# A change to a kernel

A Trainium2 kernel in raw Bass. Each change is traced through the code before it is run; then its result is given, and at the end why.

## The inputs

The reference program's inputs, by name, type and shape:

~~~text
L0_attn_x: float32 [8, 512, 128]
L0_attn_ln_w: float32 [128]
L0_attn_ln_b: float32 [128]
L0_attn_in_proj_w: float32 [772, 128]
L0_attn_conv_w: float32 [512, 4]
L0_attn_conv_b: float32 [512]
L0_attn_dt_bias: float32 [4]
L0_attn_A_log: float32 [4]
L0_attn_D: float32 [4]
L0_attn_norm_w: float32 [256]
L0_attn_out_proj_w: float32 [128, 256]
L0_ffn_w_gate: float32 [352, 128]
L0_ffn_w_up: float32 [352, 128]
L0_ffn_w_down: float32 [128, 352]
L1_attn_w_attn: float32 [384, 128]
L1_attn_b_attn: float32 [384]
L1_attn_w_proj: float32 [128, 128]
L1_attn_b_proj: float32 [128]
L1_ffn_wqkv: float32 [2, 128, 1536]
L1_ffn_q_scale: float32 [2, 64]
L1_ffn_k_scale: float32 [2, 64]
L1_ffn_wo: float32 [2, 512, 128]
L1_ffn_ln_g: float32 [2, 128]
L1_ffn_ln_b: float32 [2, 128]
L1_ffn_w1: float32 [2, 128, 682]
L1_ffn_b1: float32 [2, 682]
L1_ffn_w2: float32 [2, 341, 128]
L1_ffn_b2: float32 [2, 128]
~~~

## The kernel

This version passes the check below. Parts that the changes do not touch are left out, as marked.

~~~python
import numpy as np
from contextlib import ExitStack
import concourse.bass as bass
from concourse import mybir
F32 = mybir.dt.float32
BF16 = mybir.dt.bfloat16
U32 = mybir.dt.uint32
ALU = mybir.AluOpType
ACT = mybir.ActivationFunctionType
AX = mybir.AxisListType
P = 128
B, L, D = 8, 512, 128
TL = L // P
NT = B * TL
# ... lines 15 to 21 left out
DEPTH, H2, HD2, WIN = 2, 8, 64, 64
INNER = H2 * HD2
HID = 341
class Signal:
    def __init__(self, sem, per, depth=1):
        self.sem, self.per, self.depth = sem, per, depth
    def done(self, i, k=0, back=0):
        return i * self.per + ((self.depth - back) * self.per + k + 1)
def start(eng, *signals):
    for s in signals:
        eng.sem_inc(s.sem, s.per * s.depth)
def need(eng, s, i, k=0):
    eng.wait_ge(s.sem, s.done(i, k))
def free(eng, s, i, k=0, back=1):
    eng.wait_ge(s.sem, s.done(i, k, back))
def hold(eng, held):
    eng.sem_inc(held, 1)
# ... lines 39 to 42 left out
def mamba_phase(nc, sb, sem, g, w):
    X, MV, R, C, banks = g["X"], g["MV"], g["R"], g["consts"], g["banks"]
# ... lines 45 to 55 left out
    HT = sb("a_ht", [P, L])
# ... lines 57 to 81 left out
    S = lambda name, per: Signal(sem("a_" + name), per)
    held, ln_here = sem("a_held"), S("ln_here", 3)
    u_ready, x_u, h_ready = S("u_ready", TL), S("x_u", TL), S("h_ready", TL)
    ht_ps, ht_ready = S("ht_ps", TL), S("ht_ready", 1)
# ... lines 86 to 98 left out
    with nc.Block() as block:
        @block.vector
        def _(v):
# ... lines 102 to 112 left out
            with v.Fori(0, B) as i:
# ... lines 114 to 117 left out
                for t in range(TL):
                    j = i * TL + t
                    free(v, ht_ps, i, t)
                    v.tensor_scalar(H[:, t, :], tile2(X, j), LN[:, 0, t:t + 1], LN[:, 2, t:t + 1],
                                    ALU.subtract, ALU.mult).then_inc(h_ready.sem, 1)
                    free(v, x_u, i, t)
                    v.tensor_scalar(U[:, t, :], tile2(X, j), LN[:, 0, t:t + 1], LN[:, 1, t:t + 1],
                                    ALU.subtract, ALU.mult).then_inc(u_ready.sem, 1)
# ... lines 126 to 214 left out
        def _(p):
# ... lines 216 to 226 left out
            with p.Fori(0, B) as i:
# ... lines 228 to 251 left out
        def _(a):
            start(a, ht_ready, tap0, conv_th, z_th, sp_exp, e_ready, ex_ready, xt_ready, sq, yt_ready)
# ... lines 254 to 256 left out
            with a.Fori(0, B) as i:
                need(a, ht_ps, i, TL - 1)
                free(a, z_ps, i, TL - 1)
                a.activation(HT[:], banks[:, 4, :], ACT.Identity, bias=ln_b, scale=ln_w).then_inc(ht_ready.sem, 1)
                for b in range(4):
                    need(a, proj, i, b)
                    free(a, xc_ready, i, b)
                    a.activation(YH[:, b, :], banks[:, b, :], ACT.Identity, bias=conv_b[:, b:b + 1],
# ... lines 265 to 274 left out
                for t in range(TL):
# ... lines 276 to 286 left out
                    a.activation(XT[:, t, :], banks[:, 4 if t % 2 == 0 else 7, 0:3 * P],
                                 ACT.Identity).then_inc(xt_ready.sem, 1)
                for t in range(TL):
# ... lines 290 to 295 left out
                    a.activation(YT[:, t, :], banks[:, t % 2, 0:DI], ACT.Identity).then_inc(yt_ready.sem, 1)
        @block.tensor
        def _(pe):
            start(pe, ht_ps, proj, z_ps, seg_ps, misc_ps, xt_ps, y_ps, st_ps, yt_ps, out_ps)
            pe.wait_ge(setup, 5)
            with pe.Fori(0, B) as i:
# ... lines 302 to 305 left out
                need(pe, ht_ready, i)
                for b in range(4):
# ... lines 308 to 311 left out
                    pe.matmul(banks[:, b, :], WIN_[:, NZ + b * P:NZ + (b + 1) * P], HT[:]).then_inc(proj.sem, 1)
                for t in range(TL):
# ... lines 314 to 317 left out
                    pe.matmul(banks[:, 5 + t % 2, 0:NZ], HT[:, t * P:(t + 1) * P],
                              WIN_[:, 0:NZ]).then_inc(z_ps.sem, 1)
                for t in range(TL):
# ... lines 321 to 340 left out
                    elif t == 1:
# ... lines 342 to 384 left out
def fp4_ffn_phase(nc, sb, sem, g, w):
    X, MV, R, C, banks = g["X"], g["MV"], g["R"], g["consts"], g["banks"]
# ... lines 387 to 402 left out
    HT = sb("b_ht", [P, TL, 3 * P])
# ... lines 404 to 406 left out
    S = lambda name, per: Signal(sem("b_" + name), per)
# ... lines 408 to 414 left out
    ht_ps, ht_ready, y_ps, x_out = S("ht_ps", TL), S("ht", TL), S("y_ps", TL), S("x_out", TL)
    with nc.Block() as block:
        @block.vector
        def _(v):
            start(v, ln_here, v_ready, x_max, x_rec, x_e, x_round, g_silu, h_ready, h_max, h_rec, h_e, h_round, x_out)
            with ExitStack() as scratch:
# ... lines 421 to 438 left out
                v.tensor_tensor(wn, wn, wm, ALU.subtract).then_inc(wq, 1)
                v.wait_ge(wq, 9)
                v.tensor_tensor(blocks(raw), blocks(wn), bc(ws[:, 2, :], BLK), ALU.mult).then_inc(wq, 1)
            with v.Fori(0, B) as i:
# ... lines 443 to 446 left out
                for t in range(TL):
                    v.tensor_scalar(V[:, t * P:(t + 1) * P], tile2(X, i * TL + t), LN[:, 0, t:t + 1],
                                    LN[:, 1, t:t + 1], ALU.subtract, ALU.mult).then_inc(v_ready.sem, 1)
# ... lines 450 to 465 left out
                v.scalar_tensor_tensor(XW[:, 4, :], XW[:, 2, :], MAGIC, XW[:, 3, :], ALU.add, ALU.subtract,
# ... lines 467 to 488 left out
                for t in range(TL):
# ... lines 490 to 493 left out
                    v.scalar_tensor_tensor(HW[:, t, 3, :], HW[:, t, 2, :], MAGIC, HW[:, t, 3, :], ALU.add,
                                           ALU.subtract, reverse1=True).then_inc(h_round.sem, 1)
# ... lines 496 to 500 left out
        def _(p):
            start(p, x_scale, x_n, x_q, h_scale, h_n, h_q)
            with p.Fori(0, B) as i:
# ... lines 504 to 531 left out
        def _(a):
            start(a, x_r, xt_ready, g_th, h_r, ht_ready)
            a.preload_act_table(ACT.Exp)
            for half in range(2):
                a.wait_ge(wt_ps, half + 1)
                a.activation(WGU[:, half * FF0:(half + 1) * FF0], banks[:, half, 0:FF0],
                             ACT.Identity).then_inc(wt_ready, 1)
            a.wait_ge(wt_ps, 3)
            for k in range(3):
                a.activation(WD[0:KD[k], k, :], banks[0:KD[k], 2, k * P:(k + 1) * P],
                             ACT.Identity).then_inc(wt_ready, 1)
            with a.Fori(0, B) as i:
# ... lines 544 to 548 left out
                a.activation(XT[:], banks[:, 4, :], ACT.Identity).then_inc(xt_ready.sem, 1)
# ... lines 550 to 558 left out
                for t in range(TL):
                    need(a, ht_ps, i, t)
                    free(a, y_ps, i, t)
                    a.activation(HT[:, t, :], banks[:, 5 + t % 2, 0:3 * P], ACT.Identity).then_inc(ht_ready.sem, 1)
        @block.tensor
        def _(pe):
# ... lines 565 to 577 left out
            with pe.Fori(0, B) as i:
# ... lines 579 to 590 left out
                for t in range(TL):
                    need(pe, h_q, i, t)
                    need(pe, ht_ready, i, t - 2) if t >= 2 else free(pe, ht_ready, i, t + 2)
# ... lines 594 to 597 left out
                for t in range(TL):
                    need(pe, ht_ready, i, t)
                    need(pe, x_out, i, t - 1) if t else free(pe, x_out, i, TL - 1)
                    for k in range(3):
                        last = pe.matmul(banks[:, 7, 0:D], HT[0:KD[k], t, k * P:(k + 1) * P], WD[0:KD[k], k, :],
# ... lines 603 to 613 left out
def attention_phase(nc, sb, sem, g, w):
    X, MV, R, C, banks = g["X"], g["MV"], g["R"], g["consts"], g["banks"]
# ... lines 616 to 626 left out
    VA = [sb(f"c_va{n}", [P, TL, H1, HD1 + 1]) for n in range(2)]
    MX = sb("c_mx", [P, H1, TL])
# ... lines 629 to 638 left out
    S = lambda name, per: Signal(sem("c_" + name), per, 2)
    ln_here, v_ready, vt_ps, vt_ready = S("ln", 2), S("v", TL), S("vt_ps", TL), S("vt", 1)
    qk_ps, va_ps, qk_ready, va_ready = S("qk_ps", 2), S("va_ps", 1), S("qk", 2), S("va", 1)
# ... lines 642 to 644 left out
    s_ps, max_ready, mt_ps, mh_ready, ml_ready = (S("s_ps", 3 * H1), S("max", 3 * H1), S("mt_ps", 4), S("mh", 4),
# ... lines 646 to 648 left out
    rd_ready, on_ready, ot_ps, ot_ready = S("rd", 1), S("on", 1), S("ot_ps", TL), S("ot", 1)
# ... lines 650 to 652 left out
    with nc.Block() as block:
        @block.vector
        def _(v):
            start(v, ln_here, v_ready, part_r, va_ready, max_ready, ml_ready, o_ready, rd_ready, on_ready, x_out)
            for n in range(2):
                v.memset(QS[n][:], 0.0).then_inc(set_v, 1)
                v.memset(KS[n][:], 0.0).then_inc(set_v, 1)
                v.memset(VA[n][:], 1.0).then_inc(set_v, 1)
            v.tensor_scalar(VEC[:, 0:1], VEC[:, 0:1], HD1 ** -0.5, None, ALU.mult).then_inc(set_v, 1)
            v.wait_ge(set_v, 7)
            def normalise(i):
# ... lines 664 to 667 left out
                for t in range(TL):
                    v.tensor_scalar(V[:, t * P:(t + 1) * P], tile2(X, i * TL + t), LN[:, 0, t:t + 1],
                                    LN[:, 1, t:t + 1], ALU.subtract, ALU.mult).then_inc(v_ready.sem, 1)
            def value_copy(i, n):
                need(v, va_ps, i)
                free(v, o_ps, i, H1 - 1, back=2)
                v.tensor_copy(VA[n][:, :, :, 0:HD1],
                              banks[:, 0, :].rearrange("p (t h d) -> p t h d", t=TL, h=H1)).then_inc(va_ready.sem, 1)
            def split(i):
                need(v, part_a, i, 0)
                free(v, part_a, i, 1)
                v.tensor_tensor(REST[:], QK[:], PART[:, 0, :, :], ALU.subtract).then_inc(part_r.sem, 1)
            def split_again(i):
                need(v, part_a, i, 1)
                v.tensor_tensor(PART[:, 2, :, :], REST[:], PART[:, 1, :, :], ALU.subtract).then_inc(part_r.sem, 1)
            def maxima(i, h):
                free(v, mt_ps, i, h // 4)
                for b in range(3):
                    need(v, s_ps, i, 3 * h + b)
                    for t in HB[b]:
                        at = Q_AT[t] - 512 * b
                        last = v.tensor_reduce(MX[:, h, t:t + 1], banks[:, b, at:at + (t + 1) * P], AX.X, ALU.max)
                    last.then_inc(max_ready.sem, 1)
            def low_part(i, q):
                need(v, mh_ready, i, q)
                v.scalar_tensor_tensor(ML[:, q, :], banks[0:H1, 7, 0:P], -1.0, MH[:, q, :], ALU.mult,
                                       ALU.subtract).then_inc(ml_ready.sem, 1)
            def take_out(i, h):
                need(v, o_ps, i, h)
                free(v, on_ready, i)
                v.tensor_copy(O[:, :, h, :], banks[:, 6, 0:TL * (HD1 + 1)].rearrange("p (t d) -> p t d", t=TL))\
                    .then_inc(o_ready.sem, 1)
            def divide(i):
# ... lines 701 to 707 left out
                last.then_inc(on_ready.sem, 1)
# ... lines 709 to 712 left out
            def sequence(i, n, more):
                for s in range(H1 + LAG + 2):
# ... lines 715 to 721 left out
                    if more and s == 2:
                        normalise(i + 1)
                    if more and s == 9:
                        value_copy(i + 1, 1 - n)
                    if more and s == 10:
                        split(i + 1)
                    if more and s == 12:
# ... lines 729 to 734 left out
            with v.Fori(0, B // 2 - 1) as ii:
                for n in range(2):
                    sequence(ii * 2 + n, n, True)
            sequence(B - 2, 0, True)
            sequence(B - 1, 1, False)
        @block.scalar
        def _(a):
# ... lines 742 to 744 left out
            def turned(i):
                need(a, vt_ps, i, TL - 1)
                free(a, va_ps, i)
                a.activation(VT[:], banks[:, 0, :], ACT.Identity).then_inc(vt_ready.sem, 1)
            def parts(i):
                free(a, part_r, i, 1)
                for n in range(2):
                    need(a, qk_ps, i, n)
                    a.activation(QK[:, n, :], banks[:, 1 + n, :], ACT.Identity, bias=VEC[:, n:n + 1],
# ... lines 754 to 756 left out
                a.activation(PART[:, 0, :, :], QK[:], ACT.Identity).then_inc(part_a.sem, 1)
            def second_part(i):
                need(a, part_r, i, 0)
                a.activation(PART[:, 1, :, :], REST[:], ACT.Identity).then_inc(part_a.sem, 1)
# ... lines 761 to 769 left out
            def high_part(i, q):
                need(a, mt_ps, i, q)
                a.wait_ge(m_row[q].sem, i * 32 + 64)
                a.activation(MH[:, q, :], banks[0:H1, 7, 0:P], ACT.Identity, scale=-1.0).then_inc(mh_ready.sem, 1)
            def sequence(i, more):
                for s in range(H1 + LAG + 2):
# ... lines 776 to 779 left out
                    if more and s == 5:
                        turned(i + 1)
                    if more and s == 9:
                        parts(i + 1)
                    if more and s == 11:
                        second_part(i + 1)
                need(a, ot_ps, i, TL - 1)
                a.activation(OT[:], banks[:, 3, :], ACT.Identity).then_inc(ot_ready.sem, 1)
# ... lines 788 to 790 left out
            with a.Fori(0, B // 2 - 1) as ii:
                for n in range(2):
                    sequence(ii * 2 + n, True)
            sequence(B - 2, True)
            sequence(B - 1, False)
        @block.sync
        def _(sp):
# ... lines 798 to 805 left out
            def stack(i, n):
# ... lines 807 to 810 left out
                for j, (qp, kp) in enumerate(PAIRS):
                    rows = slice(HD1 * j, HD1 * (j + 1))
                    for dst, part, c in ((QS[n], qp, 0), (KS[n], kp, 1)):
                        sp.dma_start(dst[rows, :, :], spill[n][part, c].rearrange("(h d) t -> d h t", d=HD1))\
# ... lines 815 to 823 left out
            def sequence(i, n, more):
                for q in range(4):
                    max_row(i, q, n)
                    if more and q == 2:
                        stack(i + 1, 1 - n)
            stack(0, 0)
            with sp.Fori(0, B // 2 - 1) as ii:
                for n in range(2):
                    sequence(ii * 2 + n, n, True)
            sequence(B - 2, 0, True)
            sequence(B - 1, 1, False)
# ... lines 835 to 839 left out
        def _(pe):
            start(pe, vt_ps, qk_ps, va_ps, s_ps, mt_ps, t_ps, o_ps, ot_ps, y_ps)
            pe.wait_ge(set_d, 32)
            def turn(i):
                free(pe, va_ready, i)
# ... lines 845 to 847 left out
            def project(i):
# ... lines 849 to 856 left out
            def scores(i, n, h):
                for b in range(3):
                    need(pe, max_ready, i, 3 * (h - 1) + b) if h else free(pe, max_ready, i, 3 * (H1 - 1) + b)
# ... lines 860 to 866 left out
                    last.then_inc(s_ps.sem, 1)
            def turn_max(i, q):
                need(pe, max_ready, i, 12 * q + 11)
                need(pe, ml_ready, i, q - 1) if q else free(pe, ml_ready, i, 3)
                pe.transpose(banks[0:H1, 7, 0:P], MX[:, 4 * q:4 * q + 4, :].rearrange("p h t -> p (h t)"),
                             ident).then_inc(mt_ps.sem, 1)
# ... lines 873 to 883 left out
            def values(i, n, h):
                need(pe, p_ready, i, 3 * h + 2)
                need(pe, o_ready, i, h - 1) if h else free(pe, o_ready, i, H1 - 1)
                for qt in range(TL):
                    for kt in range(qt + 1):
                        at = K_AT[kt] + (qt - kt) * P
                        last = pe.matmul(banks[:, 6, qt * (HD1 + 1):(qt + 1) * (HD1 + 1)], PT[h % 2][:, at:at + P],
                                         VA[n][:, kt, h, :], start=kt == 0, stop=kt == qt)
                last.then_inc(o_ps.sem, 1)
            def sequence(i, n, more):
                need(pe, va_ready, i)
                need(pe, stacked, i, stacked.per - 1)
                for s in range(H1 + LAG + 2):
                    if s < H1:
                        scores(i, n, s)
                    if s >= 4 and s % 4 == 0 and s // 4 <= 4:
                        turn_max(i, s // 4 - 1)
# ... lines 901 to 904 left out
                    if more and s == 5:
                        need(pe, max_ready, i, 3 * s)
                        turn(i + 1)
                        need(pe, vt_ready, i + 1)
                    if more and s == 9:
                        need(pe, max_ready, i, 3 * s + 2)
                        project(i + 1)
                        need(pe, qk_ready, i + 1, 1)
                        need(pe, va_ready, i + 1)
                need(pe, on_ready, i)
# ... lines 915 to 925 left out
            project(0)
            with pe.Fori(0, B // 2 - 1) as ii:
                for n in range(2):
                    sequence(ii * 2 + n, n, True)
            sequence(B - 2, 0, True)
            sequence(B - 1, 1, False)
SPAN = WIN + P
KH = [P, P, HID - 2 * P]
LAYER = {}
for _name, _width in (("wqkv", 3 * INNER), ("wo", 4 * D), ("w1", 2 * HID), ("w2", 3 * D), ("ln_g", 1), ("ln_b", 1),
                      ("b1", 6), ("q_scale", HD2), ("k_scale", HD2), ("b2", D)):
# ... lines 937 to 964 stand in the diff
    MASK, ROT, SEL = w["masks"], w["rotary"], w["selectors"]
    identb, band_q0, band_q, band_k = MASK[:, 0, :], MASK[:, 3:5, :], MASK[:, 5:7, :], MASK[:, 7:9, :]
    W = sb("d_w", [P, LAYER_WIDTH])
    TAB = sb("d_tab", [P, 4, TL, HD2])
    Y = sb("d_y", [P, NT, D])
    YS = sb("d_ys", [P, TL, D])
    HT = sb("d_ht", [P, L])
    SQ = sb("d_sq", [P, 2 * INNER])
    SS = sb("d_ss", [P, 3, TL, 2 * H2])
    QA = sb("d_qa", [P, 2, 2 * INNER])
    QB = sb("d_qb", [P, 2, 2 * INNER])
    QN = sb("d_qn", [P, TL, 2 * INNER])
    VA = sb("d_va", [P, TL, H2, HD2 + 1])
    QT = sb("d_qt", [P, 4, L])
    KZ = sb("d_kz", [P, H2, WIN + L])
    QTB = sb("d_qtb", [P, 4, L], BF16)
    KZB = sb("d_kzb", [P, H2, WIN + L], BF16)
    MX = sb("d_mx", [P, TL, H2])
    MB = sb("d_mb", [P, TL, 2, H2])
    MHB = sb("d_mhb", [P, TL, H2], BF16)
    MLB = sb("d_mlb", [P, TL, H2], BF16)
    MR = sb("d_mr", [P, L], BF16)
    PT = sb("d_pt", [P, 3, H2, SPAN])
    RD = sb("d_rd", [P, TL, H2])
    ON = sb("d_on", [P, 2, INNER])
    OT = sb("d_ot", [P, 2, INNER])
# ... lines 991 to 998 left out
    wqkv, w1 = W[:, LAYER["wqkv"]], W[:, LAYER["w1"]]
    wo = W[:, LAYER["wo"]].rearrange("p (c n) -> p c n", c=4)
    w2 = W[:, LAYER["w2"]].rearrange("p (c n) -> p c n", c=3)
    b1, b2 = W[:, LAYER["b1"]], W[:, LAYER["b2"]]
    held_pe, held_sp = sem("d_held_pe"), sem("d_held_sp")
    held_v, held_p, fill, fill_p, yinit = (sem("d_held_v"), sem("d_held_p"), sem("d_fill"), sem("d_fill_p"),
                                           sem("d_yinit"))
    w_in, tabs, added = sem("d_w_in"), sem("d_tabs"), sem("d_added")
    S = lambda name, per: Signal(sem("d_" + name), per)
    staged = S("staged", 1)
    ht_ps, ht_ready, qk_ps = S("ht_ps", 1), S("ht", 2), S("qk_ps", TL)
    squares, ss_ready, rotated = S("squares", TL), S("ss", TL), S("rotated", TL)
# ... lines 1011 to 1017 stand in the diff
    rr_eps, rr_ready, hn_ready, hn_ps, hnt_ready = S("rr_eps", 1), S("rr", 1), S("hn", TL), S("hn_ps", 1), S("hnt", 1)
    g_ps, a_ps, gl_ready, gg_ready, b2_ready = S("g_ps", 3), S("a_ps", 3), S("gl", 3), S("gg", 3), S("b2", 1)
    y2_ps, y2_ready = S("y2_ps", 1), S("y2", 1)
    def heads(ap, n):
        return ap.rearrange("p (h d) -> p h d", h=n)
    def for_heads(ap, n):
        return ap.unsqueeze(1).to_broadcast([ap.shape[0], n, ap.shape[1]])
    def pair(*step):
        return 4 + 2 * PAIR[step]
    def of_sequence(s):
        return Y[:, bass.ds(s * TL, TL), :]
    with nc.Block() as block:
        @block.vector
        def _(v):
            start(v, staged, ss_ready, rotated, max_ready, m_low, rd_ready, on_ready, y1_ready, st_ready, ag_ready, hn_ready,
                  gg_ready, y2_ready)
            v.memset(HS[0:1, 0, WIN:D], 0.0).then_inc(fill, 1)
            v.memset(KZ[:], 0.0).then_inc(fill, 1)
            v.tensor_tensor(Y[:], X[:], bc(MV[:, :, 0], D), ALU.subtract).then_inc(yinit, 1)
# ... lines 1037 to 1040 left out
            def rotary_tables(l):
# ... lines 1042 to 1052 left out
            def turn_in(i, s):
                free(v, ht_ps, i)
                v.tensor_copy(YS[:], of_sequence(s)).then_inc(staged.sem, 1)
            def project(i, s, t):
                need(v, squares, i, t)
                v.tensor_reduce(SS[:, 0, t, :], heads(SQ[:], 2 * H2), AX.X, ALU.add).then_inc(ss_ready.sem, 1)
                need(v, qk_ready, i, t - 2) if t >= 2 else free(v, qk_ready, i, t + 2)
                for c in range(2):
                    src = heads(banks[:, 1 + c, :], H2)
                    a_, b_ = (heads(q[:, t % 2, c * INNER:(c + 1) * INNER], H2) for q in (QA, QB))
                    v.tensor_tensor(a_, src, for_heads(TAB[:, 2 * c, t, :], H2), ALU.mult)
                    v.tensor_tensor(b_[:, :, 0:32], src[:, :, 32:64],
                                    for_heads(TAB[:, 2 * c + 1, t, 0:32], H2), ALU.mult)
                    last = v.tensor_tensor(b_[:, :, 32:64], src[:, :, 0:32],
                                           for_heads(TAB[:, 2 * c + 1, t, 32:64], H2), ALU.mult)
                last.then_inc(rotated.sem, 1)
            def scores(i, s, t, b):
                at = pair("scores", t, b)
                need(v, s_ps, i, 2 * t + b)
# ... lines 1072 to 1088 stand in the diff
                o = banks[:, at:at + 2, 0:4 * (HD2 + 1)].rearrange("p b (h d) -> p b h d", h=4)
                v.reciprocal(RD[:, t, :].rearrange("p (b h) -> p b h", b=2), o[:, :, :, HD2])\
                    .then_inc(rd_ready.sem, 1)
                need(v, rd_ready, i, t)
                need(v, ot_ps, i, t - 2) if t >= 2 else free(v, ot_ps, i, t + 2)
                for b in range(2):
                    last = v.tensor_tensor(heads(ON[:, t % 2, b * 256:(b + 1) * 256], 4), o[:, b, :, 0:HD2],
                                           bc(RD[:, t, 4 * b:4 * b + 4], HD2), ALU.mult)
                last.then_inc(on_ready.sem, 1)
            def out(i, s, t):
# ... lines 1099 to 1105 stand in the diff
                need(v, st_ready, i, TL - 1)
# ... lines 1107 to 1112 stand in the diff
                    v.tensor_scalar(HN[:, t, :], HS[:, t, :], AG[:, t, 0:1], RR[:, 1, t:t + 1], ALU.subtract,
                                    ALU.mult).then_inc(hn_ready.sem, 1)
            def hidden(i, s, k):
                need(v, a_ps, i, k)
                need(v, gl_ready, i, k)
                free(v, y2_ps, i)
                v.scalar_tensor_tensor(GG[0:KH[k], k, :], banks[0:KH[k], pair("hidden", k) + 1, :],
                                       b1[0:KH[k], k:k + 1], GL[0:KH[k], k, :], ALU.add,
                                       ALU.mult).then_inc(gg_ready.sem, 1)
            def down(i, s):
                need(v, y2_ps, i)
                need(v, b2_ready, i)
# ... lines 1125 to 1132 stand in the diff
        def _(p):
            start(p, floor, rn_ready, summed, qk_ready, half_ready, rr_eps, rr_ready, b2_ready)
            p.memset(KZB[:], 0.0).then_inc(fill_p, 1)
            p.memset(VA[:], 1.0).then_inc(fill_p, 1)
            p.memset(HT[:], 0.0).then_inc(fill_p, 1)
            p.memset(MR[:], 0.0).then_inc(fill_p, 1)
            p.wait_ge(yinit, 2)
            def project(i, s, t):
                need(p, ss_ready, i, t)
                hold(p, held_p)
                p.tensor_scalar(SS[:, 1, t, :], SS[:, 0, t, :], 1e-24, None, ALU.max).then_inc(floor.sem, 1)
                need(p, floor, i, t)
                p.tensor_tensor(SS[:, 2, t, :], SS[:, 1, t, :], g["mhalf"][:, 0:2 * H2], ALU.pow)\
                    .then_inc(rn_ready.sem, 1)
                need(p, rotated, i, t)
                p.tensor_tensor(QA[:, t % 2, :], QA[:, t % 2, :], QB[:, t % 2, :], ALU.add).then_inc(summed.sem, 1)
                need(p, rn_ready, i, t)
                need(p, summed, i, t)
                free(p, kt_ps, i, t)
                p.tensor_tensor(heads(QN[:, t, :], 2 * H2), heads(QA[:, t % 2, :], 2 * H2),
                                bc(SS[:, 2, t, :], HD2), ALU.mult).then_inc(qk_ready.sem, 1)
            def turn_q(i, s, t):
                need(p, qt_ready, i, t)
                free(p, s_ps, i, 2 * TL - 1)
# ... lines 1157 to 1163 stand in the diff
                p.tensor_scalar(RR[:, 0, :], AG[:, :, 1], EPS, None, ALU.add).then_inc(rr_eps.sem, 1)
                need(p, rr_eps, i)
                p.tensor_tensor(RR[:, 1, :], RR[:, 0, :], g["mhalf"][:, 0:TL], ALU.pow).then_inc(rr_ready.sem, 1)
                need(p, shifted, i, 47)
# ... lines 1168 to 1174 stand in the diff
            sp.wait_ge(fill, 2)
            with sp.Fori(0, DEPTH) as l:
                sp.wait_ge(y2_ready.sem, l * B + 1)
                hold(sp, held_sp)
                sp.dma_start(W[:], w["d_w"][bass.ds(l, 1), :, :].rearrange("a p n -> (a p) n")).then_inc(w_in, 16)
                with sp.Fori(0, B) as s:
                    i = l * B + s
                    need(sp, y1_ready, i, TL - 1)
                    hold(sp, held_sp)
                    free(sp, hn_ready, i, TL - 1)
                    hold(sp, held_sp)
# ... lines 1186 to 1190 left out
        def _(a):
            start(a, ht_ready, squares, va_ready, qt_ready, kz_ready, mr_ready, p_ready, ot_ready, hnt_ready, gl_ready)
            a.wait_ge(fill, 2)
            a.wait_ge(fill_p, 4)
            def turn_in(i, s):
                need(a, ht_ps, i)
                a.activation(HT[0:64, :], banks[0:64, 0, :], ACT.Identity).then_inc(ht_ready.sem, 1)
                a.activation(HT[64:P, 1:L], banks[64:P, 0, 0:L - 1], ACT.Identity).then_inc(ht_ready.sem, 1)
            def project(i, s, t):
                need(a, qk_ps, i, t)
                need(a, ss_ready, i, t - 1) if t else free(a, ss_ready, i, TL - 1)
                a.activation(SQ[:].rearrange("p (b n) -> p b n", b=2), banks[:, 1:3, :],
                             ACT.Square).then_inc(squares.sem, 1)
# ... lines 1204 to 1210 stand in the diff
                free(a, t_ps, i, 2 * TL - 1)
                free(a, half_ready, i, TL - 1)
                a.activation(QT[:, :, t * P:(t + 1) * P], banks[:, 0, :].rearrange("p (c t) -> p c t", c=4),
                             ACT.Identity).then_inc(qt_ready.sem, 1)
            def turn_k(i, s, t):
                ks = slice(WIN + t * P, WIN + (t + 1) * P)
                need(a, kt_ps, i, t)
                free(a, t_ps, i, 2 * TL - 1)
                for half in range(2):
# ... lines 1220 to 1226 stand in the diff
                a.activation(MR[0:2 * H2, :], banks[0:2 * H2, pair("turn_max"), :], ACT.Identity)\
                    .then_inc(mr_ready.sem, 1)
            def weigh(i, s, t, b):
                n = SPAN if t < TL - 1 else P
                at = pair("weigh", t, b)
                need(a, t_ps, i, 2 * t + b)
                need(a, o_ps, i, t - 2) if t == 3 else free(a, o_ps, i, TL - 1)
                a.activation(PT[:, t % 3, 4 * b:4 * b + 4, 0:n].rearrange("p (c h) q -> p c h q", c=2),
                             banks[:, at:at + 2, 0:2 * SPAN].rearrange("p c (h q) -> p c h q", h=2)[:, :, :, 0:n],
                             ACT.Exp).then_inc(p_ready.sem, 1)
            def turn_o(i, s, t):
                need(a, ot_ps, i, t)
                need(a, y1_ps, i, t - 2) if t >= 2 else free(a, y1_ps, i, t + 2)
                a.activation(OT[:, t % 2, :], banks[:, pair("turn_o", t), :], ACT.Identity).then_inc(ot_ready.sem, 1)
            def norm(i, s):
                need(a, hn_ps, i)
                a.activation(HNT[:], banks[:, pair("norm"), :], ACT.Identity, bias=W[:, LAYER["ln_b"]],
                             scale=W[:, LAYER["ln_g"]]).then_inc(hnt_ready.sem, 1)
            def hidden(i, s, k):
                need(a, g_ps, i, k)
                free(a, gg_ready, i, k)
                a.activation(GL[0:KH[k], k, :], banks[0:KH[k], pair("hidden", k), :], ACT.Gelu,
                             bias=b1[0:KH[k], 3 + k:4 + k]).then_inc(gl_ready.sem, 1)
            layers(a, dict(turn_in=turn_in, project=project, value=value, turn_q=turn_q, turn_k=turn_k,
                           turn_max=turn_max, weigh=weigh, turn_o=turn_o, norm=norm, hidden=hidden), lambda l: None)
        @block.tensor
        def _(pe):
            start(pe, ht_ps, qk_ps, qt_ps, kt_ps, v_ps, s_ps, mt_ps, t_ps, o_ps, ot_ps, y1_ps, hn_ps, g_ps, a_ps, y2_ps)
            pe.wait_ge(fill, 2)
            pe.wait_ge(fill_p, 4)
            def weights_in(l):
                pe.wait_ge(w_in, l * 16 + 16)
                hold(pe, held_pe)
            def turn_in(i, s):
                free(pe, qt_ready, i, TL - 1)
                need(pe, staged, i)
                for t in range(TL):
                    last = pe.transpose(banks[:, 0, t * P:(t + 1) * P], YS[:, t, :], ident)
                last.then_inc(ht_ps.sem, 1)
            def project(i, s, t):
                need(pe, ht_ready, i, 1)
                if t:
# ... lines 1269 to 1285 stand in the diff
                need(pe, qt_ready, i, t - 1) if t else need(pe, ht_ready, i, 1)
                for c in range(4):
                    last = pe.transpose(banks[:, 0, c * P:(c + 1) * P], QN[:, t, c * P:(c + 1) * P], ident)
# ... lines 1289 to 1309 stand in the diff
                              for_heads(band, 2), start=True, stop=False)
                    for e in range(2):
                        h = 4 * b + 2 * c + e
                        last = pe.matmul(banks[:, at + c, e * SPAN:(e + 1) * SPAN],
                                         QTB[:, h // 2, t * P:(t + 1) * P], KZB[:, h, t * P:t * P + SPAN],
# ... lines 1315 to 1322 stand in the diff
                last.then_inc(mt_ps.sem, 1)
            def weigh(i, s, t, b):
# ... lines 1325 to 1332 stand in the diff
                    need(pe, p_ready, i, 2 * t - 1) if b == 0 else need(pe, on_ready, i, t - 2)
                band = band_k.rearrange("p a b -> p (a b)")[:, 0:n]
                for c in range(2):
                    pe.matmul(banks[:, at + c, 0:2 * SPAN].rearrange("p (h q) -> p h q", h=2)[:, :, 0:n], identb,
                              for_heads(band, 2), start=True, stop=False)
                    for e in range(2):
                        h = 4 * b + 2 * c + e
                        out_ = banks[:, at + c, e * SPAN:e * SPAN + n]
                        pe.matmul(out_, SEL[:, h, :], MR[:, t * P:t * P + n], start=False, stop=False)
                        last = pe.matmul(out_, KZ[:, h, WIN + t * P:WIN + (t + 1) * P],
                                         QT[:, h // 2, t * P:t * P + n], start=False, stop=e == 1)
                last.then_inc(t_ps.sem, 1)
            def attend(i, s, t):
                at = pair("attend", t)
                need(pe, p_ready, i, 2 * t + 1)
                need(pe, p_ready, i, 2 * t + 2) if t < 3 else need(pe, on_ready, i, 2)
                for h in range(H2):
                    c = (h % 4) * (HD2 + 1)
                    last = pe.matmul(banks[:, at + h // 4, c:c + HD2 + 1], PT[:, t % 3, h, 0:P], VA[:, t, h, :],
                                     start=True, stop=True)
                    if t:
                        last = pe.matmul(banks[0:64, at + h // 4, c:c + HD2 + 1], PT[:, (t - 1) % 3, h, P:SPAN],
                                         VA[:, t - 1, h, :], start=False, stop=True, skip_group_check=True)
                last.then_inc(o_ps.sem, 1)
            def turn_o(i, s, t):
# ... lines 1358 to 1367 stand in the diff
                last.then_inc(ot_ps.sem, 1)
            def out(i, s, t):
                need(pe, ot_ready, i, t)
                for c in range(4):
# ... lines 1372 to 1390 stand in the diff
                need(pe, gg_ready, i, 2)
                for t in range(TL):
                    for k in range(3):
# ... lines 1394 to 1402 stand in the diff
    stats, aggr, power = sem(tag + "_stats"), sem(tag + "_aggr"), sem(tag + "_power")
    held, moved = sem(tag + "_held"), sem(tag + "_moved")
    with nc.Block() as block:
        @block.vector
        def _(v):
            with v.Fori(0, B) as i:
                for t in range(TL):
                    v.bn_stats(BN[:, t, :], tile2(X, i * TL + t)).then_inc(stats, 1)
                v.wait_ge(stats, i * TL + TL)
                hold(v, held)
# ... lines 1413 to 1418 left out
        def _(p):
            p.wait_ge(moved, B)
# ... lines 1421 to 1423 left out
def build(nc, dram, out, phases):
    with ExitStack() as ctx:
# ... lines 1426 to 1429 left out
        g = {"X": sb("x", [P, NT, D]), "MV": sb("mv", [P, NT, 2]), "R": sb("r", [P, 2, NT]), "BN": sb("bn", [P, TL, 6]), "BA": sb("ba", [P, TL, 2]),
             "mhalf": sb("mhalf", [P, NT]), "magic": sb("magic", [P, 1]),
             "zero": sb("zero", [P, 1]), "consts": sb("consts_sb", [P, 4, P]),
             "banks": ctx.enter_context(nc.psum_tensor("banks", [P, 8, 512], F32))}
# ... lines 1434 to 1463 left out
        for n, (phase, stats) in enumerate(phases):
            with ExitStack() as inner:
# ... lines 1466 to 1469 left out
                if stats:
# ... lines 1471 to 1483 left out
def kernel(**inputs):
# ... lines 1485 to 1490 left out
    out = nc.dram_tensor("out", (B, L, D), F32, kind="ExternalOutput").ap()
# ... lines 1492 to 1494 left out
def layout(inputs):
    a = {k: np.asarray(v) for k, v in inputs.items()}
    rows = lambda *v: np.ascontiguousarray(np.broadcast_to(np.concatenate(v), (P, sum(len(x) for x in v))))
# ... lines 1498 to 1505 left out
    o["a_row"] = rows(a["L0_attn_dt_bias"], a["L0_attn_A_log"], a["L0_attn_D"])
# ... lines 1507 to 1519 left out
    f = {k: a["L1_ffn_" + k] for k in ("wqkv", "wo", "w1", "w2", "ln_g", "ln_b", "b1", "b2", "q_scale", "k_scale")}
    o["d_w"] = np.stack([np.concatenate(
        [f["wqkv"][n], blk(f["wo"][n], 4), f["w1"][n], blk(f["w2"][n], 3), f["ln_g"][n][:, None],
# ... lines 1523 to 1528 left out
def rotary():
    f = np.float32
    half = np.arange(0, HD2, 2, dtype=f)
    freqs = np.arange(L, dtype=f)[:, None] * (f(1) / f(10000) ** (half / f(HD2)))[None, :]
    base = (half + f(0.4 * HD2)) / f(1.4 * HD2)
    scale = base[None, :] ** ((np.arange(L, dtype=f) - f(L // 2)) / f(WIN // 2))[:, None]
    cos, sin, scale = (np.concatenate([m, m], 1) for m in (np.cos(freqs), np.sin(freqs), scale))
    sin[:, :HD2 // 2] *= -1
    t = np.stack([cos * scale * 8, sin * scale * 8, cos / scale, sin / scale]).astype(f)
    return np.ascontiguousarray(t.reshape(4, TL, P, HD2).transpose(2, 0, 1, 3))
def selectors():
    s = np.zeros((P, H2, P))
    for h in range(H2):
        s[h, h] = s[H2 + h, h] = 1
# ... lines 1543 to 1551 left out
~~~

## The check

Each version is built for the chip and then run in the instruction-level simulator with its race detector on. The run must end, and the outputs must be finite and agree with the reference within bounds. A version can fail by a data race, a semaphore race, a deadlock, NaN or inf, wrong values, a read of memory that it has not written, or a refusal by the build. The simulator fills memory that was never written with NaN and refuses most reads of bytes that still belong to an earlier tile.

## Change 1, to the kernel above

~~~diff
--- before.py
+++ after.py
@@ -937,28 +937,28 @@
     _at = max((s.stop for s in LAYER.values()), default=0)
     LAYER[_name] = slice(_at, _at + _width)
 LAYER_WIDTH = LAYER["b2"].stop
-FRONT = ("turn_in", "project", "turn_q", "turn_k", "value")
-ORDER = [("scores", 0, 0), ("scores", 0, 1), ("turn_in",), ("scores", 1, 0), ("scores", 1, 1), ("project", 0),
-         ("scores", 2, 0), ("scores", 2, 1), ("scores", 3, 0), ("scores", 3, 1), ("turn_max",), ("project", 1),
-         ("weigh", 0, 0), ("weigh", 0, 1), ("weigh", 1, 0), ("weigh", 1, 1), ("attend", 0), ("project", 2),
-         ("weigh", 2, 0), ("weigh", 2, 1), ("attend", 1), ("project", 3), ("weigh", 3, 0), ("weigh", 3, 1),
-         ("attend", 2), ("turn_q", 0), ("turn_o", 0), ("turn_k", 0), ("out", 0), ("attend", 3), ("turn_o", 1),
-         ("value", 0), ("out", 1), ("turn_o", 2), ("turn_q", 1), ("out", 2), ("turn_o", 3), ("turn_k", 1),
-         ("out", 3), ("value", 1), ("turn_q", 2), ("turn_k", 2), ("value", 2), ("value", 3), ("norm",),
-         ("turn_q", 3), ("hidden", 0), ("hidden", 1), ("hidden", 2), ("turn_k", 3), ("down",)]
+FRONT = ("turn_in", "project", "turn_q", "turn_k", "value", "scores", "turn_max")
+ORDER = [("turn_in",), ("weigh", 0, 0), ("project", 0), ("weigh", 0, 1), ("weigh", 1, 0), ("weigh", 1, 1),
+         ("attend", 0), ("project", 1), ("weigh", 2, 0), ("weigh", 2, 1), ("attend", 1), ("project", 2),
+         ("weigh", 3, 0), ("weigh", 3, 1), ("attend", 2), ("turn_q", 0), ("turn_o", 0), ("project", 3), ("out", 0),
+         ("attend", 3), ("turn_o", 1), ("turn_q", 1), ("out", 1), ("turn_o", 2), ("value", 0), ("out", 2),
+         ("turn_o", 3), ("turn_q", 2), ("out", 3), ("turn_k", 0), ("value", 1), ("turn_k", 1), ("scores", 0, 0),
+         ("scores", 0, 1), ("value", 2), ("turn_k", 2), ("scores", 1, 0), ("scores", 1, 1), ("stats",),
+         ("turn_q", 3), ("turn_k", 3), ("scores", 2, 0), ("scores", 2, 1), ("norm",), ("scores", 3, 0),
+         ("scores", 3, 1), ("hidden", 0), ("turn_max",), ("hidden", 1), ("hidden", 2), ("value", 3), ("down",)]
 PAIRED = ("scores", "turn_max", "weigh", "attend", "turn_o", "norm", "hidden", "down")
 PAIR = {step: n % 2 for n, step in enumerate(step for step in ORDER if step[0] in PAIRED)}
 def take(steps, i, s, front=True, back=True):
     for name, *k in ORDER:
         if name in steps and (front if name in FRONT else back):
             steps[name](i + 1, s + 1, *k) if name in FRONT else steps[name](i, s, *k)
-def layers(eng, steps, layer_start):
+def layers(eng, steps, layer_start, last_steps=None):
     with eng.Fori(0, DEPTH) as l:
         layer_start(l)
         take(steps, l * B - 1, -1, back=False)
         with eng.Fori(0, B - 1) as s:
             take(steps, l * B + s, s)
-        take(steps, l * B + (B - 1), B - 1, front=False)
+        take(last_steps or steps, l * B + (B - 1), B - 1, front=False)
 def local_phase(nc, sb, sem, g, w):
     X, MV, R, C, banks = g["X"], g["MV"], g["R"], g["consts"], g["banks"]
     ident = C[:, 0, :]
@@ -1011,7 +1011,7 @@
     floor, rn_ready, summed, qk_ready = S("floor", TL), S("rn", TL), S("summed", TL), S("qk", TL)
     qt_ps, kt_ps, v_ps = S("qt_ps", TL), S("kt_ps", TL), S("v_ps", TL)
     qt_ready, kz_ready, half_ready, va_ready = S("qt", TL), S("kz", TL), S("half", TL), S("va", TL)
-    s_ps, max_ready, m_high, m_low = S("s_ps", 2 * TL), S("max", 2 * TL), S("m_high", TL), S("m_low", 3 * TL)
+    s_ps, max_ready, m_high, m_low = S("s_ps", 2 * TL), S("max", 2 * TL), S("m_high", TL), S("m_low", 3)
     mt_ps, mr_ready, t_ps, p_ready = S("mt_ps", 1), S("mr", 1), S("t_ps", 2 * TL), S("p", 2 * TL)
     o_ps, rd_ready, on_ready, ot_ps, ot_ready = S("o_ps", TL), S("rd", TL), S("on", TL), S("ot_ps", TL), S("ot", TL)
     y1_ps, y1_ready, shifted, st_ready, ag_ready = S("y1_ps", TL), S("y1", TL), S("shifted", 48), S("st", TL), S("ag", TL)
@@ -1072,17 +1072,15 @@
                 v.tensor_reduce(MX[:, t, 4 * b:4 * b + 4].rearrange("p (b h) -> p b h", b=2),
                                 banks[:, at:at + 2, 0:2 * SPAN].rearrange("p b (h k) -> p b h k", h=2),
                                 AX.X, ALU.max).then_inc(max_ready.sem, 1)
-                if b == 0:
-                    return
-                need(v, max_ready, i, 2 * t + 1)
-                v.tensor_scalar(MHB[:, t, :], MX[:, t, :], -1.0, None, ALU.mult).then_inc(m_low.sem, 1)
-                need(v, m_low, i, 3 * t)
-                v.scalar_tensor_tensor(MLB[:, t, :], MX[:, t, :], -1.0, MHB[:, t, :], ALU.mult,
-                                       ALU.subtract).then_inc(m_low.sem, 1)
+            def turn_max(i, s):
+                need(v, max_ready, i, 2 * TL - 1)
+                v.tensor_scalar(MHB[:], MX[:], -1.0, None, ALU.mult).then_inc(m_low.sem, 1)
+                need(v, m_low, i, 0)
+                v.scalar_tensor_tensor(MLB[:], MX[:], -1.0, MHB[:], ALU.mult, ALU.subtract).then_inc(m_low.sem, 1)
                 free(v, mt_ps, i)
-                v.tensor_copy(MB[:, t, 0, :], MHB[:, t, :])
-                need(v, m_low, i, 3 * t + 1)
-                v.tensor_copy(MB[:, t, 1, :], MLB[:, t, :]).then_inc(m_low.sem, 1)
+                v.tensor_copy(MB[:, :, 0, :], MHB[:])
+                need(v, m_low, i, 1)
+                v.tensor_copy(MB[:, :, 1, :], MLB[:]).then_inc(m_low.sem, 1)
             def attend(i, s, t):
                 at = pair("attend", t)
                 need(v, o_ps, i, t)
@@ -1099,7 +1097,7 @@
                 need(v, y1_ps, i, t)
                 yt = tile2(Y, s * TL + t)
                 v.tensor_tensor(yt, banks[:, pair("turn_o", t) + 1, 0:D], yt, ALU.add).then_inc(y1_ready.sem, 1)
-            def norm(i, s):
+            def stats(i, s):
                 need(v, shifted, i, 47)
                 for t in range(TL):
                     v.bn_stats(ST[:, t, :], HS[:, t, :]).then_inc(st_ready.sem, 1)
@@ -1107,6 +1105,7 @@
                 hold(v, held_v)
                 for t in range(TL):
                     v.bn_aggr(AG[:, t, :], ST[:, t, :]).then_inc(ag_ready.sem, 1)
+            def norm(i, s):
                 need(v, rr_ready, i)
                 free(v, hn_ps, i)
                 for t in range(TL):
@@ -1125,8 +1124,8 @@
                 ys = of_sequence(s)
                 v.tensor_tensor(ys, banks[:, pair("down"), :].rearrange("p (t d) -> p t d", t=TL), ys,
                                 ALU.add).then_inc(y2_ready.sem, 1)
-            layers(v, dict(turn_in=turn_in, project=project, scores=scores, attend=attend, out=out, norm=norm,
-                           hidden=hidden, down=down), rotary_tables)
+            layers(v, dict(turn_in=turn_in, project=project, scores=scores, turn_max=turn_max, attend=attend,
+                           out=out, stats=stats, norm=norm, hidden=hidden, down=down), rotary_tables)
             need(v, y2_ready, DEPTH * B - 1)
             v.tensor_tensor(X[:], X[:], Y[:], ALU.add).then_inc(added, 1)
         @block.gpsimd
@@ -1157,7 +1156,7 @@
                 hold(p, held_p)
                 ts = slice(t * P, (t + 1) * P)
                 p.tensor_copy(QTB[:, :, ts], QT[:, :, ts]).then_inc(half_ready.sem, 1)
-            def norm(i, s):
+            def stats(i, s):
                 need(p, ag_ready, i, TL - 1)
                 free(p, hn_ready, i, TL - 1)
                 hold(p, held_p)
@@ -1168,7 +1167,7 @@
                 hold(p, held_p)
                 ys = of_sequence(s)
                 p.tensor_tensor(ys, ys, for_heads(b2, TL), ALU.add).then_inc(b2_ready.sem, 1)
-            layers(p, dict(project=project, turn_q=turn_q, norm=norm), lambda l: None)
+            layers(p, dict(project=project, turn_q=turn_q, stats=stats), lambda l: None)
         @block.sync
         def _(sp):
             sp.sem_inc(shifted.sem, 48)
@@ -1204,7 +1203,7 @@
             def value(i, s, t):
                 need(a, v_ps, i, t)
                 free(a, o_ps, i, TL - 1)
-                a.activation(VA[:, t, :, 0:HD2], heads(banks[:, 3 - t % 2, :], H2),
+                a.activation(VA[:, t, :, 0:HD2], heads(banks[:, 3, :], H2),
                              ACT.Identity).then_inc(va_ready.sem, 1)
             def turn_q(i, s, t):
                 need(a, qt_ps, i, t)
@@ -1220,7 +1219,7 @@
                     rows = slice(64 * half, 64 * half + 64)
                     for dst in (KZ, KZB):
                         last = a.activation(dst[rows, half::2, ks],
-                                            banks[rows, 1, :].rearrange("p (c t) -> p c t", c=4), ACT.Identity)
+                                            banks[rows, 1 + t % 2, :].rearrange("p (c t) -> p c t", c=4), ACT.Identity)
                 last.then_inc(kz_ready.sem, 1)
             def turn_max(i, s):
                 need(a, mt_ps, i)
@@ -1269,17 +1268,13 @@
                     need(pe, rotated, i, t - 1)
                 else:
                     free(pe, kz_ready, i, TL - 1)
-                    free(pe, va_ready, i, TL - 1)
                 for c in range(2):
                     last = pe.matmul(banks[:, 1 + c, :], HT[:, t * P:(t + 1) * P], wqkv[:, c * INNER:(c + 1) * INNER])
                 last.then_inc(qk_ps.sem, 1)
             def value(i, s, t):
-                if t >= 2:
-                    need(pe, va_ready, i, t - 2)
-                else:
-                    free(pe, va_ready, i, 2)
-                    need(pe, rotated, i, TL - 1)
-                pe.matmul(banks[:, 3 - t % 2, :], HT[:, t * P:(t + 1) * P], wqkv[:, 2 * INNER:3 * INNER])\
+                need(pe, ht_ready, i, 1)
+                need(pe, va_ready, i, t - 1) if t else free(pe, va_ready, i, TL - 1)
+                pe.matmul(banks[:, 3, :], HT[:, t * P:(t + 1) * P], wqkv[:, 2 * INNER:3 * INNER])\
                     .then_inc(v_ps.sem, 1)
             def turn_q(i, s, t):
                 need(pe, qk_ready, i, t)
@@ -1289,21 +1284,21 @@
                 last.then_inc(qt_ps.sem, 1)
             def turn_k(i, s, t):
                 need(pe, qk_ready, i, t)
-                need(pe, kz_ready, i, t - 1) if t else need(pe, rotated, i, TL - 1)
+                need(pe, kz_ready, i, t - 2) if t >= 2 else need(pe, rotated, i, TL - 1)
                 for c in range(4):
-                    last = pe.transpose(banks[:, 1, c * P:(c + 1) * P],
+                    last = pe.transpose(banks[:, 1 + t % 2, c * P:(c + 1) * P],
                                         QN[:, t, INNER + c * P:INNER + (c + 1) * P], ident)
                 last.then_inc(kt_ps.sem, 1)
             def scores(i, s, t, b):
                 at = pair("scores", t, b)
                 need(pe, half_ready, i, t)
                 need(pe, kz_ready, i, t)
-                if t:
+                if t == 0:
+                    free(pe, y1_ready, i, 2 + b)
+                elif t == 3 and b == 1:
+                    free(pe, hnt_ready, i)
+                else:
                     need(pe, max_ready, i, 2 * (t - 1) + b)
-                elif b == 0:
-                    free(pe, gg_ready, i, 2)
-                else:
-                    free(pe, y2_ready, i)
                 band = (band_q if t else band_q0).rearrange("p a b -> p (a b)")[:, 0:SPAN]
                 for c in range(2):
                     pe.matmul(banks[:, at + c, 0:2 * SPAN].rearrange("p (h k) -> p h k", h=2), identb,
@@ -1315,8 +1310,8 @@
                                          start=False, stop=e == 1)
                 last.then_inc(s_ps.sem, 1)
             def turn_max(i, s):
-                need(pe, m_low, i, 3 * TL - 1)
-                need(pe, max_ready, i, 2 * TL - 2)
+                need(pe, m_low, i, 2)
+                need(pe, max_ready, i, 2 * TL - 1)
                 for t in range(TL):
                     last = pe.transpose(banks[0:2 * H2, pair("turn_max"), t * P:(t + 1) * P],
                                         MB[:, t, :, :].rearrange("p a h -> p (a h)"), ident)
@@ -1325,8 +1320,8 @@
                 n = SPAN if t < TL - 1 else P
                 at = pair("weigh", t, b)
                 need(pe, mr_ready, i)
-                if t == 0 and b == 0:
-                    need(pe, max_ready, i, 2 * TL - 1)
+                if t == 0:
+                    free(pe, gg_ready, i, 2) if b == 0 else free(pe, y2_ready, i)
                 elif t == 1:
                     need(pe, p_ready, i, b)
                 elif t > 1:
@@ -1358,10 +1353,10 @@
                 need(pe, on_ready, i, t)
                 if t == 0:
                     need(pe, p_ready, i, 2 * TL - 1)
-                elif t % 2:
-                    need(pe, y1_ready, i, (t - 1) // 2)
+                elif t == 2:
+                    need(pe, on_ready, i, TL - 1)
                 else:
-                    need(pe, on_ready, i, TL - 1)
+                    need(pe, y1_ready, i, t // 2)
                 for c in range(4):
                     last = pe.transpose(banks[:, pair("turn_o", t), c * P:(c + 1) * P],
                                         ON[:, t % 2, c * P:(c + 1) * P], ident)
@@ -1372,19 +1367,21 @@
                     last = pe.matmul(banks[:, pair("turn_o", t) + 1, 0:D], OT[:, t % 2, c * P:(c + 1) * P],
                                      wo[:, c, :], start=c == 0, stop=c == 3)
                 last.then_inc(y1_ps.sem, 1)
-            def norm(i, s):
-                need(pe, y1_ready, i, TL - 2)
+            def norm(i, s, more=True):
                 need(pe, hn_ready, i, TL - 1)
+                need(pe, max_ready, i + 1, TL) if more else need(pe, y1_ready, i, TL - 2)
                 for t in range(TL):
                     last = pe.transpose(banks[:, pair("norm"), t * P:(t + 1) * P], HN[:, t, :], ident)
                 last.then_inc(hn_ps.sem, 1)
-            def hidden(i, s, k):
+            def hidden(i, s, k, more=True):
                 at = pair("hidden", k)
                 need(pe, hnt_ready, i)
                 if k == 0:
-                    need(pe, y1_ready, i, TL - 1)
-                elif k == 2:
+                    need(pe, max_ready, i + 1, TL + 2) if more else need(pe, y1_ready, i, TL - 1)
+                elif k == 1:
                     need(pe, gg_ready, i, 0)
+                elif more:
+                    need(pe, mr_ready, i + 1)
                 pe.matmul(banks[0:KH[k], at, :], w1[:, HID + k * P:HID + k * P + KH[k]], HNT[:]).then_inc(g_ps.sem, 1)
                 pe.matmul(banks[0:KH[k], at + 1, :], w1[:, k * P:k * P + KH[k]], HNT[:]).then_inc(a_ps.sem, 1)
             def down(i, s):
@@ -1394,9 +1391,11 @@
                         last = pe.matmul(banks[:, pair("down"), t * P:(t + 1) * P], GG[0:KH[k], k, t * P:(t + 1) * P],
                                          w2[0:KH[k], k, :], start=k == 0, stop=k == 2)
                 last.then_inc(y2_ps.sem, 1)
-            layers(pe, dict(turn_in=turn_in, project=project, value=value, turn_q=turn_q, turn_k=turn_k,
-                            scores=scores, turn_max=turn_max, weigh=weigh, attend=attend, turn_o=turn_o, out=out,
-                            norm=norm, hidden=hidden, down=down), weights_in)
+            steps = dict(turn_in=turn_in, project=project, value=value, turn_q=turn_q, turn_k=turn_k,
+                         scores=scores, turn_max=turn_max, weigh=weigh, attend=attend, turn_o=turn_o, out=out,
+                         norm=norm, hidden=hidden, down=down)
+            alone = dict(norm=lambda i, s: norm(i, s, False), hidden=lambda i, s, k: hidden(i, s, k, False))
+            layers(pe, steps, weights_in, steps | alone)
 def norm_stats(nc, sb, sem, g, tag):
     X, MV, R = g["X"], g["MV"], g["R"]
     BN, BA = g["BN"], g["BA"]
~~~

### Trace

1. The hunks in order.
   - `FRONT` gains "scores" and "turn_max". `ORDER` is rewritten with a new "stats" step, so every `PAIR` value (banks 4,5 or 6,7) is recomputed. `layers` gains `last_steps`.
   - `m_low` goes from `3 * TL` to 3 per sequence.
   - Vector: the MHB, MLB and MB work moves out of `scores` into `turn_max`, and `norm` splits into `stats` and `norm`. The step dicts follow.
   - Pool: `norm` becomes `stats`.
   - Scalar: `value` reads bank 3 only, and `turn_k` reads bank `1 + t % 2`.
   - Tensor: `project` drops a `va_ready` wait. `value` uses bank 3, and `turn_k` uses banks 1 and 2. New waits appear in `scores`, `turn_max`, `weigh`, `norm` and `hidden`, with an `alone` variant for the last sequence.

2. PAIR by hand over the 30 paired steps; 0 is banks 4,5 and 1 is banks 6,7.
   - weigh00 0, weigh01 1, weigh10 0, weigh11 1, attend0 0, weigh20 1, weigh21 0, attend1 1, weigh30 0, weigh31 1.
   - attend2 0, turn_o0 1, attend3 0, turn_o1 1, turn_o2 0, turn_o3 1.
   - scores00 0, 01 1, 10 0, 11 1, 20 0, 21 1, norm 0, scores30 1, scores31 0.
   - hidden0 1, turn_max 0, hidden1 1, hidden2 0, down 1.

3. `weigh`, `attend` and `turn_o` against the previous user of each pair.
   - weigh00 follows hidden2 of i-1. `free(pe, gg_ready, i, 2)` waits for 3i+3, which is the 3 initial increments plus all earlier ones.
   - weigh01 follows down: `free(pe, y2_ready, i)`.
   - weigh10 and weigh11 wait on p 0 and 1. attend0 waits on p 2 (weigh10).
   - weigh20 waits on p 3, weigh21 on on 0, attend1 on p 4, weigh30 on p 5, weigh31 on on 1, attend2 on p 6, attend3 on on 2.
   - turn_o0 waits on p 7, turn_o1 on y1 0, turn_o2 on on 3, turn_o3 on y1 1.
   Each is the exact previous reader, so these close.

4. Does scores00/01 of i+1 wait for out2/out3 of i? `free(pe, y1_ready, i, 2 + b)`, called with i+1, waits for 4(i+1)+3 and 4(i+1)+4. The count after out2 of i is 4+4i+3, so it matches. scores10, 11, 20 and 21 wait on max 0, 1, 2 and 3, each the same pair's previous use.

5. In the steady loop, norm follows scores20: `need(pe, max_ready, i + 1, TL)` is index 4, correct. scores30 sits on pair 1, and the previous user of that pair is scores21, index 5. Its wait is the else branch, `need(pe, max_ready, i, 2 * (t - 1) + b)` = 2·2+0 = index 4, which is scores20. Is index 5 reached some other way? In the steady loop Tensor's norm first does `need(pe, hn_ready, i, TL - 1)`. Vector issues the `hn_ready` instructions after its scores21 reduce. The Trainium skill, on the Vector engine, says that the next op does not start until the pipe of the one before has drained, so the bank read has ended. The steady loop closes through that wait alone.

6. The preamble `take(steps, l * B - 1, -1, back=False)` now runs scores, because scores is in FRONT, but norm is not. Tensor's tail there is scores11, turn_q3, turn_k3, scores20, scores21, scores30, scores31, turn_max, value3. With i = 0 and `max_ready` starting at 8:
   - scores20 (banks 4,5) waits for max 11, then raises `s_ps` index 4.
   - scores21 (banks 6,7) waits for max 12, then raises `s_ps` index 5.
   - scores30 (banks 6,7) waits for max 8+4+1 = 13, which Vector reaches on finishing scores20.
   - Vector then does `need(v, s_ps, i, 5)` and reduces `banks[:, 6:8, 0:2 * SPAN]`; only that makes the count 14.

7. Can another wait of scores30 cover index 5?
   - `half_ready` 3 comes from Pool's turn_q, which waits `qt_ready` and the previous sequence's `s_ps`.
   - `kz_ready` 3 comes from Scalar's turn_k, which waits `kt_ps` 3 and the previous sequence's `t_ps`.
   - Neither depends on Vector's reduce of scores21. Tensor's turn_q3 and turn_k3 stand before scores20 and scores21, so their waits cannot help either.
   - The `free(pe, hnt_ready, i)` wait belongs to scores31.
   So the first matmul of scores30, `pe.matmul(banks[:, at + c, ...], identb, ..., start=True)` with at = 6, may write bank 6 while Vector reads banks 6 and 7. Count 13 is reached just as Vector turns to scores21, so the overlap is natural as well as unordered. On the chip this is the Tensor-write against Vector-read collision that the Trainium skill, on PSUM, describes as a hardware error.

8. The rest of the preamble. scores31 on pair 0 follows scores20, whose index 4 scores30 has waited for. In layer 1, scores00 follows hidden2, covered by down's `need(pe, gg_ready, i, 2)`. scores01 follows down, covered by `w_in`, which sync issues only after `y2_ready.sem >= l * B + 1`. turn_max follows scores31 with max 7.

9. The tail steps. hidden0 follows scores30: max TL+2 = 6, correct. hidden1 follows hidden0: gg 0. hidden2 follows turn_max: `mr_ready` of i+1. scores31 follows norm: hnt of i. In the last sequence, norm waits y1 2 (turn_o2) and hidden0 waits y1 3 (turn_o3), while hidden2 follows norm through hnt. down needs gg 2.

10. Banks 1 to 3. turn_k 0 and 1 wait `rotated` TL-1. turn_k 2 and 3 wait `kz_ready` t-2, the same bank. project 0 waits the previous kz 3. value t waits va t-1 on bank 3. Dropping the `va_ready` wait from project is harmless, as project writes banks 1 and 2 only. attend reads VA with no `va_ready` wait, but `p_ready` is raised by Scalar after its value steps.

11. `m_low`: MHB, MLB and the final MB copy give three increments. Waits on 0, 1 and 2 match per=3, and `start` adds 3. The shapes [P, TL, H2] agree, and `free(v, mt_ps, i)` guards MB. MR is rewritten only after Scalar has waited for all weighs of the previous sequence.

12. Does the new order form a cycle? Tensor's norm needs max of i+1 index 4 and hn of i; Vector runs scores20, scores21, then norm. hn needs `rr_ready` from Pool's stats, placed earlier. Tensor's turn_max needs Vector's turn_max, which follows only hidden0's `a_ps` and `gl_ready`, both issued before. No cycle appears.

13. One fault stands. In every layer's preamble, first at layer 0, scores(3,0) rewrites banks 6,7 after a wait for scores(2,0), while nothing orders it with Vector's read of scores(2,1). The steady loop hides this behind norm's `hn_ready` wait, which the preamble does not run. The missing order exists on every schedule and is met before the first output. The forecast is a data race in PSUM.

Verdict before the run: it fails with a data race (chance of passing: 5 in 100).

### Result

The version failed with a data race.

~~~text
PsumBankConflict: PSUM bank conflict (core 0): PE WRITE(banks) and the earlier DVE READ(banks) both use PSUM bank 6, partitions 0-31, and nothing orders them: the earlier instruction is DVE instruction #2427 and engine PE is only synchronized with DVE instructions through #2426.
Prior Instruction I-7188 : DVE TensorReduce wait:S[d_s_ps]>=R[DVE_tmp_7185] out=[dt.float32@d_mx_set+20:[[32, 128], [1, 4]]] in=[dt.float32@banks_set+3072:[[4096, 128], [512, 2], [192, 2], [1, 192]]] op=AluOpType.max axis=AxisListType.X  update:S[d_max]++1
Current Instruction I-8471 :  PE Matmult wait:S[d_max]>=R[PE_tmp_8468] out=[dt.float32@banks_set+3072:[[4096, 128], [1, 384]]] in=[dt.bfloat16@masks_sb_set+640:[[1152, 128], [0, 2], [1, 192]], dt.bfloat16@masks_sb_set:[[1152, 128], [1, 128]]] start_tensor_calc=True stop_tensor_calc=False tile_size=(128, 128) tile_position=(0, 0) 
~~~

## Trying a fix

Step 6, with 7 and 13, found it: `d_mx_set+20` is t=2, b=1, `banks_set+3072` is bank 6, and PE's `d_max` wait reaches DVE #2426, not reduce #2427. Scores(3,0) must wait for index 5 directly, as the preamble runs no norm.

~~~diff
--- before.py
+++ after.py
@@ -1299,5 +1299,5 @@
                     free(pe, hnt_ready, i)
                 else:
-                    need(pe, max_ready, i, 2 * (t - 1) + b)
+                    need(pe, max_ready, i, 2 * t - 1 if t == 3 else 2 * (t - 1) + b)
                 band = (band_q if t else band_q0).rearrange("p a b -> p (a b)")[:, 0:SPAN]
                 for c in range(2):
~~~

Only t = 3, b = 0 changes, from index 4 to 5, so banks 6 and 7 are free in preamble and steady loop alike. Vector reduces scores(2,1) before norm, and Tensor has issued those scores, so no cycle arises. Scores(3,1) keeps index 4 covered through the later count. The other pair reuses match their previous readers; the remaining risk is a hidden fault behind this one or in left-out lines. Chance of passing: 88 in 100.

The patched version passed the check.

The passing run confirms that the wait at `2 * t - 1` supplies the missing order; the patched version was not run on a chip. The patch cures the fault. It gives up the overlap of Tensor's writes for scores(3,0) with Vector's reduce of scores(2,1) in the preamble, an overlap that was the fault itself. The change is kept in full, and the printed bank reuses show no second place to mend.

## Why change 1 failed

The deciding rule is that two engines on one PSUM bank and quadrant need an order between them, direct or through other waits. It stands in the message and in the Trainium skill's page on PSUM. By that page an overlap on trn2 raises a hardware error and can give wrong reads, so the results on a chip could be wrong (not run).

In the passing kernel the eight scores steps alternated with no paired step between them, so index `2 * (t - 1) + b` named the right reader.

The trace in hindsight. The forecast of a data race was right, by the true cause. Step 6 decided it, with count 13 against 14, and step 7 ruled out the other waits.

Step 12 is false in "which follows only hidden0's `a_ps` and `gl_ready`". Vector's turn_max also stands behind scores(3,0) and scores(3,1), which wait for `s_ps` 6 and 7, and behind hidden0's `free(v, y2_ps, i)`, and it has `free(v, mt_ps, i)` itself. Tensor issues those scores earlier, and the two `free` waits ask only for the sequence before, so no cycle follows.

Step 3 leaves out the first sequence of each layer. There weigh00 follows the preamble's turn_max and weigh01 follows scores30. `need(pe, mr_ready, i)` covers both.

Step 5 leaves out an exception to the rule that it quotes: a next Vector op that is not held may start before the pipe of the one before is empty. The steady loop still closes, because `hn_ready` is raised on completion by later instructions of the same in-order queue. The message counts in the same way, with "synchronized with DVE instructions through #2426".

The patched version's pass shows no further fault in the simulator, deadlock included. It settles nothing about the chip.

To carry over. When a reordered step list reassigns alternating PSUM banks, recompute for each step the last reader of its pair and check that its own wait, or one before it, orders it after that reader, also in the prologue, where the steps that supplied the missing order may not run.
